# A change to a kernel

A Trainium2 kernel in Tile. Each change is traced through the code before it is run; then its result is given, and at the end why.

## The inputs

From the reference program:

~~~python
kernel_name = 'mk_gnn_preln_d4_gnn_r8_f90d67'
~~~

The reference program's inputs, by name, type and shape:

~~~text
x: float32 [6250, 128]
src: int32 [100000]
dst: int32 [100000]
edge_type_32: int32 [100000]
edge_weight1: float32 [100000, 1]
L0_gnn_W_fuse: float32 [128, 256]
L0_gnn_b_fuse: float32 [128]
L0_gnn_W_in: float32 [128, 128]
L0_gnn_b_in: float32 [128]
L0_gnn_complex_weight: float32 [65, 2]
L0_gnn_alpha: float32 []
L0_gnn_gamma: float32 [128]
L0_gnn_beta: float32 [128]
L1_gnn_weight: float32 [8, 128, 128]
L1_gnn_w_comp: float32 [32, 8]
L1_gnn_bias_param: float32 [128]
L2_gnn_W_gat: float32 [128, 128]
L2_gnn_att_src: float32 [8, 16]
L2_gnn_att_dst: float32 [8, 16]
L2_gnn_b_gat: float32 [128]
L2_gnn_W1: float32 [128, 512]
L2_gnn_b1: float32 [512]
L2_gnn_W2: float32 [512, 128]
L2_gnn_b2: float32 [128]
L2_gnn_ln1_g: float32 [128]
L2_gnn_ln1_b: float32 [128]
L2_gnn_ln2_g: float32 [128]
L2_gnn_ln2_b: float32 [128]
~~~

## The kernel

This version passes the check below. Parts that the changes do not touch are left out, as marked.

~~~python
from contextlib import ExitStack
import numpy as np
import concourse.bass as bass
import concourse.tile as tile
from concourse import mybir
from concourse._compat import with_exitstack
from concourse.masks import make_identity
F32 = mybir.dt.float32
I32 = mybir.dt.int32
BF16 = mybir.dt.bfloat16
F16 = mybir.dt.float16
AF = mybir.ActivationFunctionType
OP = mybir.AluOpType
AX = mybir.AxisListType
PSUM = bass.MemoryType.PSUM
DVE = mybir.EngineType.DVE
N = 6250
D = 128
E = 100000
P = 125
W = N // P
EC = E // P
CH = 128
# ... lines 24 to 27 left out
R = 32
B = 8
H = 8
C = D // H
FF = 512
FB = FF // D
NF = D // 2 + 1
D0 = D + 8
SW = D + H
# ... lines 37 to 41 left out
FP = 128
FW = 49
FN = FP * FW
GN = 4
GW = FP // GN
NG = FW * GW
GB = (NG + 127) // 128
RL = 16
GMAX = CH - RL + 1
OVR = 6256
EPAD = 512
HG = FW * GN
HB = 8
EP = 125
LL = 782
LP = 128
HALO = 40
LK = LL + HALO
LT = 16
RW = D + 2 * H
ZROW = LP * LK
DUMMY = LP * LL + HALO
BROWS = LP * (LL + 2)
BIG = 1e30
F32R = mybir.dt.float32r
F8 = mybir.dt.float8e4
MULTI = 15
GD = 4
GS = 7
DW = 42
DW0 = 36
LE = 114
LE0 = 216
# ... lines 75 to 79 left out
def general(ctx: ExitStack, tc: tile.TileContext, a: dict, out: bass.AP, ident):
    nc = tc.nc
    TT, TS, STT = nc.vector.tensor_tensor, nc.vector.tensor_scalar, nc.vector.scalar_tensor_tensor
    const = ctx.enter_context(tc.tile_pool(name="gconst", bufs=1))
    dram = ctx.enter_context(tc.tile_pool(name="gdram", bufs=1, space=bass.MemoryType.DRAM))
# ... lines 85 to 92 left out
    def nodes(table):
        return table.rearrange("(w p) d -> p w d", p=P)
    def layer_norm(pool, dst, src):
# ... lines 96 to 98 left out
        nc.vector.tensor_reduce(m, src, AX.X, OP.add)
        TS(m, m, 1.0 / D, None, op0=OP.mult)
        TT(dst, src, m[:, :, None].to_broadcast([P, W, D]), OP.subtract)
        nc.scalar.activation(sq, dst, AF.Square)
        nc.vector.tensor_reduce(v, sq, AX.X, OP.add)
        nc.scalar.activation(v, v, AF.Sqrt, bias=eps[:P], scale=1.0 / D)
        nc.vector.reciprocal(v, v)
        TT(dst, dst, v[:, :, None].to_broadcast([P, W, D]), OP.mult)
    def ln_relu(pool, dst, src):
        layer_norm(pool, dst, src)
        TS(dst, dst, 0.0, None, op0=OP.max)
    def bc_row(row):
        return row[:, None, :].to_broadcast([P, W, row.shape[-1]])
    def leaky(dst, z):
        STT(dst, z, NEG_SLOPE, z, op0=OP.mult, op1=OP.max)
    class Windows:
        def __getitem__(self, k):
            if k % LOADS == 0:
                _, self.values = nc.values_load_multi_w_load_instructions(
                    chunk_win[0:1, k:min(k + LOADS, NK)], engines=[DVE], min_val=0, max_val=W - 1,
                    skip_runtime_bounds_check_because="it counts at most W - 1 window ends")
            return self.values[k % LOADS]
    def gather(tile_, table, idx, k):
        nc.gpsimd.indirect_dma_start(
            out=tile_, out_offset=None, in_=table,
            in_offset=bass.IndirectOffsetOnAxis(ap=idx[:, k:k + 1], axis=0))
    def one_hot(pool, k, weight=None):
        s = pool.tile([CH, P], F32, name="one_hot")
        if weight is None:
# ... lines 128 to 134 left out
    def aggregate(acc, table, idx, width, weight=None, tag=""):
        wins = Windows()
        with tc.tile_pool(name=f"rows{tag}", bufs=12) as rp, tc.tile_pool(name=f"hot{tag}", bufs=6) as hp, \
                tc.tile_pool(name=f"agg_ps{tag}", bufs=6, space=PSUM) as ap:
            for k in range(NK):
                win = wins[k]
                rows = rp.tile([CH, width], F32, name="rows")
# ... lines 142 to 157 left out
    nc.gpsimd.iota(node_iota, pattern=[[1, P]], base=0, channel_multiplier=0,
                   allow_small_or_imprecise_dtypes=True)
# ... lines 160 to 169 left out
    table1 = dram.tile([N * R, D], F32, name="table1")
# ... lines 171 to 177 left out
    lp = early.enter_context(tc.tile_pool(name="l0", bufs=1))
# ... lines 179 to 182 left out
    with tc.tile_pool(name="sort", bufs=1) as sp, tc.tile_pool(name="sort2", bufs=2) as sp2, \
# ... lines 184 to 208 left out
        TS(win, dst_f, float(P), None, op0=OP.is_ge)
# ... lines 210 to 216 left out
        for w in range(W):
            hit = sp2.tile([P, EC], F32, name="hit")
            TS(hit, win, float(w), None, op0=OP.is_equal)
            run = sp2.tile([P, EC], F32, name="run")
# ... lines 221 to 224 left out
        before = sp.tile([P, P], F32, name="before")
        nc.gpsimd.memset(before, 1.0)
        nc.gpsimd.affine_select(before, before, pattern=[[1, P]], compare_op=OP.is_gt, fill=0.0,
                                base=0, channel_multiplier=-1)
        row_base = pp.tile([P, W], F32, name="row_base")
        nc.tensor.matmul(row_base, before, total, start=True, stop=True)
# ... lines 231 to 234 left out
        TS(n_chunk_i, n_chunk_i, 7, None, op0=OP.arith_shift_right)
# ... lines 236 to 240 left out
        base = sp.tile([P, W], F32, name="base")
# ... lines 242 to 252 left out
        TS(pos_i, pos_i, 7, None, op0=OP.arith_shift_right)
        row_i = sp.tile([P, EC], I32, name="row_i")
        STT(row_i, lane, float(NK), pos_i, op0=OP.mult, op1=OP.add)
# ... lines 256 to 261 left out
        with tc.tile_pool(name="prep", bufs=1) as qp, tc.tile_pool(name="prep_ps", bufs=1, space=PSUM) as pq:
# ... lines 263 to 309 left out
    with tc.tile_pool(name="slots_in", bufs=1) as sp:
# ... lines 311 to 313 left out
        nc.gpsimd.iota(chunk_iota, pattern=[[1, NK]], base=0, channel_multiplier=0,
                       allow_small_or_imprecise_dtypes=True)
# ... lines 316 to 325 left out
    with tc.tile_pool(name="l0b", bufs=1) as bp, tc.tile_pool(name="l0w", bufs=2) as wp:
# ... lines 327 to 330 left out
        TS(dinv, cnt, 1.0, None, op0=OP.add)
# ... lines 332 to 334 left out
        TS(rc, cnt, 1.0, None, op0=OP.max)
# ... lines 336 to 338 left out
        with tc.tile_pool(name="l0ps", bufs=2, space=PSUM) as pp:
# ... lines 340 to 361 left out
            for w0, n in blocks:
                cols = slice(w0 * P, (w0 + n) * P)
# ... lines 364 to 368 left out
    with tc.tile_pool(name="l1", bufs=1) as bp:
        acc = bp.tile([P, W, D], F32, name="acc1")
        with tc.tile_pool(name="l1h", bufs=1) as l1h, tc.tile_pool(name="l1w", bufs=2) as wp, \
# ... lines 372 to 391 left out
        aggregate(acc, table1, rel_idx, D, weight=norm, tag="1")
# ... lines 393 to 396 left out
    with tc.tile_pool(name="l2", bufs=1) as lp:
        h = lp.tile([P, W, D], F32, name="h2")
        acc = lp.tile([P, W, SW], F32, name="acc2")
        w1 = lp.tile([D, FF], F32, name="w1")
        nc.sync.dma_start(w1, a["L2_gnn_W1"])
        w2 = lp.tile([D, FB, D], F32, name="w2")
        nc.sync.dma_start(w2, a["L2_gnn_W2"].rearrange("(f p) d -> p f d", p=D))
        b1 = column(a["L2_gnn_b1"], D, FB)
        rows2 = {key: row_bcast(a[f"L2_gnn_{key}"], D)
                 for key in ("att_src", "att_dst", "b_gat", "b2", "ln1_g", "ln1_b", "ln2_g", "ln2_b")}
        with tc.tile_pool(name="l2a", bufs=1) as l2a:
# ... lines 408 to 413 left out
            with tc.tile_pool(name="l2h", bufs=1) as l2h, tc.tile_pool(name="l2w", bufs=2) as wp, \
# ... lines 415 to 443 left out
            with tc.tile_pool(name="mrows", bufs=12) as rp, tc.tile_pool(name="mhot", bufs=6) as hp, \
                    tc.tile_pool(name="mdiag", bufs=3) as dp, tc.tile_pool(name="mps", bufs=3, space=PSUM) as ap:
                for k in range(NK):
                    win = wins[k]
                    rows = rp.tile([CH, H], F32, name="mrow")
# ... lines 449 to 473 left out
        with tc.tile_pool(name="grows", bufs=12) as rp, tc.tile_pool(name="ghot", bufs=6) as hp, \
                tc.tile_pool(name="gsm", bufs=6) as sp, tc.tile_pool(name="gps", bufs=6, space=PSUM) as ap:
            for k in range(NK):
                win = wins[k]
                rows = rp.tile([CH, SW], F32, name="grow")
                ends = rp.tile([CH, 2 * H], F32, name="gend")
# ... lines 480 to 494 left out
        with tc.tile_pool(name="l2f", bufs=1) as fp, tc.tile_pool(name="l2fw", bufs=2) as wp, \
# ... lines 496 to 524 left out
    with tc.tile_pool(name="l3", bufs=1) as lp:
# ... lines 526 to 529 left out
        with tc.tile_pool(name="ln3", bufs=1) as lnp:
# ... lines 531 to 534 left out
        TS(h, h, ALPHA, None, op0=OP.mult)
# ... lines 536 to 546 left out
def fast(tc: tile.TileContext, a: dict, out: bass.AP, pre: dict):
    with ExitStack() as ctx:
        _fast(ctx, tc, a, out, pre)
def in_turn(n, *stages):
    for turn in range(n + len(stages) - 1):
        for at, stage in reversed(list(enumerate(stages))):
            if 0 <= turn - at < n:
                stage(turn - at)
def _fast(ctx, tc, a, out, pre):
    nc = tc.nc
    TT, TS, STT = nc.vector.tensor_tensor, nc.vector.tensor_scalar, nc.vector.scalar_tensor_tensor
    ident, eps, deg = pre["ident"], pre["eps"], pre["deg"]
    P, W = FP, FW
    const = ctx.enter_context(tc.tile_pool(name="fconst", bufs=1))
    dram = ctx.enter_context(tc.tile_pool(name="fdram", bufs=1, space=bass.MemoryType.DRAM))
    right = ExitStack()
    base = right.enter_context(tc.tile_pool(name="fbase", bufs=1, side="right"))
# ... lines 564 to 571 left out
    def nodes(table):
        return table.rearrange("(w p) d -> p w d", p=P)
# ... lines 574 to 577 left out
    def layer_norm(pool, dst, src, n, relu=False, scale=None):
# ... lines 579 to 588 left out
        if scale is not None:
            TT(v, v, scale, OP.mult)
        STT(m, mv[:, :n, 0], -1.0, v, op0=OP.mult, op1=OP.mult)
        for i in range(n):
            nc.scalar.activation(dst[:, i, :], src[:, i, :], AF.Relu if relu else AF.Identity,
                                 bias=m[:, i:i + 1], scale=v[:, i:i + 1])
    def bc_row(row, n):
        return row[:, None, :].to_broadcast([P, n, row.shape[-1]])
    def leaky(dst, z):
        STT(dst, z, NEG_SLOPE, z, op0=OP.mult, op1=OP.max)
    def gather(tile_, table, idx, k):
        nc.gpsimd.indirect_dma_start(
            out=tile_, out_offset=None, in_=table,
            in_offset=bass.IndirectOffsetOnAxis(ap=idx[:, k:k + 1], axis=0))
    def transposed(pp, sp, src, n, name):
        ps = pp.tile([D, 4, P], F32, name=f"{name}_ps")
        for i in range(n):
            nc.tensor.transpose(ps[:, i, :], src[:, i, :], ident)
        t = sp.tile([D, 4 * P], F32, name=name)
        nc.scalar.copy(t[:, :n * P], ps[:, :n, :].rearrange("d n p -> d (n p)"))
        return t
    def lanes(table):
        return table[0:ZROW].rearrange("(p k) d -> p k d", k=LK)
    dinv = const.tile([P, W], F32, name="fdinv")
    rc = const.tile([P, W], F32, name="frc")
    end_row = const.tile([P, W], I32, name="end_row")
    begin_row = const.tile([P, W], I32, name="begin_row")
    def list_end(name, w0, le):
        n = W - w0
        return dict(w0=w0, le=le, e0=E - LP * le, n=n, name=name,
                    src=const.tile([LP, le], I32, name=f"src_{name}"),
                    same=const.tile([LP, le], F32, name=f"same_{name}"),
                    end=const.tile([P, n], I32, name=f"end_{name}"),
                    carry=const.tile([P, n], I32, name=f"carry_{name}"),
                    scan=dram.tile([LP * le + 1, D], F32, name=f"scan_{name}"),
                    carried=dram.tile([LP + 1, D], F32, name=f"carried_{name}"))
    end0, end3 = list_end("e0", DW0, LE0), list_end("e3", DW, LE)
    table1 = dram.tile([FN * R, D], F32, name="ftable1")
    table2 = dram.tile([FN, SW], F32, name="ftable2")
    begins = dram.tile([BROWS, H], F32, name="begins")
    scan1 = dram.tile([ZROW + 1, D], F32, name="scan1")
    scan2 = dram.tile([ZROW + 1, RW], F32, name="scan2")
    x_kept = dram.tile([FN, D], F32, name="x_kept")
    z_at = [dram.tile([FN, D], F32, name=f"z_at{i}") for i in range(2)]
    z_first = dram.tile([FN, D], F32, name="z_first")
    h_rows = dram.tile([FN, D], F32, name="h_rows")
    adj = dram.tile([DW, P, W * P], F8, name="adj")
    long = base.tile([P, FN], F32, name="long")
    by_node = long.rearrange("p (w d) -> p w d", d=D)
    mid = ExitStack()
    x = mid.enter_context(tc.tile_pool(name="fxp", bufs=1, side="right")).tile([P, W, D], F32, name="fx")
    wr_stack = ExitStack()
    wr = wr_stack.enter_context(tc.tile_pool(name="fwr", bufs=1, side="right")).tile([D, R, D], F32, name="fwr")
    TS(dinv, deg, 1.0, None, op0=OP.add)
    nc.scalar.activation(dinv, dinv, AF.Sqrt)
    nc.vector.reciprocal(dinv, dinv)
    TS(rc, deg, 1.0, None, op0=OP.max)
    nc.vector.reciprocal(rc, rc)
    lists = ExitStack()
    late = lists.enter_context(tc.tile_pool(name="flate", bufs=1))
    src_l = late.tile([LP, LK], I32, name="lane_src")
    norm_l = late.tile([LP, LK], F32, name="lane_norm")
# ... lines 651 to 657 stand in the diff
    iota_v = keyp.tile([CH, HG, 2], BF16, name="iota_v")
    nc.gpsimd.iota(iota_v, pattern=[[1, HG], [0, 2]], base=0, channel_multiplier=0,
                   allow_small_or_imprecise_dtypes=True)
    lane_sum = keyp.tile([CH, DW * GW // 4], F32, name="lane_sum")
    key_v = keyp.tile([CH, GB * 128], BF16, name="key_v")
    key_s = keyp.tile([CH, GB * 128], BF16, name="key_s")
    w1t = keyp.tile([D, D], F32, name="fw1t")
    w2t = keyp.tile([D, D], F32, name="fw2t")
    bias0 = keyp.tile([D, 1], F32, name="fbias0")
# ... lines 667 to 673 left out
    with tc.tile_pool(name="csr_k", bufs=1) as sp, tc.tile_pool(name="csr_kps", bufs=2, space=PSUM) as pp2:
        gstart = sp.tile([128, GB], F32, name="p_gstart")
        nc.vector.memset(gstart, 0.0)
        whole = NG // 128
        nc.sync.dma_start(gstart[:, :whole], starts[0:whole * 128].rearrange("(b p) -> p b", p=128))
        nc.sync.dma_start(gstart[:NG - whole * 128, whole:], starts[whole * 128:NG].rearrange("(p o) -> p o", o=1))
        row_i = sp.tile([128, GB], I32, name="p_row")
        nc.vector.tensor_copy(row_i, gstart)
        TS(row_i, row_i, 4, None, op0=OP.arith_shift_right)
        got = sp.tile([128, GB, CH], I32, name="p_got")
# ... lines 684 to 688 left out
        nc.gpsimd.iota(first, pattern=[[128 * GN, GB]], base=0, channel_multiplier=GN,
                       allow_small_or_imprecise_dtypes=True)
        flat = got.rearrange("p b c -> p (b c)")
        cols = [128, GB, CH]
        t_i = sp.tile(cols, I32, name="p_ti")
        loc = sp.tile(cols, F32, name="p_loc")
        ok = sp.tile(cols, F32, name="p_ok")
        key = sp.tile(cols, F32, name="p_key")
        fl = lambda t: t.rearrange("p b c -> p (b c)")
        TS(fl(t_i), flat, 13, None, op0=OP.arith_shift_right)
        TT(loc, t_i, first[:, :, None].to_broadcast(cols), OP.subtract)
        TS(fl(ok), fl(loc), 0.0, None, op0=OP.is_ge)
        STT(fl(ok), fl(loc), float(GN), fl(ok), op0=OP.is_lt, op1=OP.mult)
        TS(fl(t_i), flat, 8191, None, op0=OP.bitwise_and)
        TS(fl(t_i), fl(t_i), 7, None, op0=OP.arith_shift_right)
        STT(fl(key), fl(t_i), float(GN), fl(loc), op0=OP.mult, op1=OP.add)
        STT(fl(key), fl(key), 1.0, fl(ok), op0=OP.add, op1=OP.mult)
# ... lines 706 to 708 left out
        for b0 in range(0, GB, 4):
            n = min(4, GB - b0)
            for t, to in ((key, key_v), (loc, key_s)):
# ... lines 712 to 714 left out
                nc.scalar.copy(to[:, b0 * 128:(b0 + n) * 128], ps[:, :n, :].rearrange("p b c -> p (b c)"))
    with tc.tile_pool(name="fwrb", bufs=2) as qp, tc.tile_pool(name="fwr_ps", bufs=2, space=PSUM) as pq:
# ... lines 717 to 725 left out
    with tc.tile_pool(name="fprep", bufs=1) as qp, tc.tile_pool(name="fprep_ps", bufs=1, space=PSUM) as pq:
# ... lines 727 to 743 left out
        TS(cw, cw, dft_s, None, op0=OP.mult)
# ... lines 745 to 757 left out
        STT(w1t, ws_ps, alpha, w1t, op0=OP.mult, op1=OP.add)
        bs_ps = pq.tile([D, 1], F32, name="bs_ps")
        nc.tensor.matmul(bs_ps, filt, b_in, start=True, stop=True)
        STT(bias0, bs_ps, alpha, b_fuse, op0=OP.mult, op1=OP.add)
    def lane_list(t, line):
        last = (LP - 1) * LL - HALO
# ... lines 764 to 769 left out
    def end_chores(sp, e):
        nc.vector.memset(e["same"][:, 0:1], 0.0)
        le, w0, n = e["le"], e["w0"], e["n"]
        TT(e["same"][:, 1:], e["dst"][:, 1:], e["dst"][:, :le - 1], OP.is_equal)
        edge = sp.tile([P, LP - 1], F32, name="edge")
        nc.gpsimd.iota(edge, pattern=[[le, LP - 1]], base=le, channel_multiplier=0,
                       allow_small_or_imprecise_dtypes=True)
        yield
        at = {}
        for key in ("last", "first"):
            t = sp.tile([P, W - DW0], F32, name=f"{key}_e")[:, :n]
            if key == "last":
                TS(t, pre["ends"][:, w0:], -1.0 - e["e0"], None, op0=OP.add)
            else:
                TT(t, pre["ends"][:, w0:], deg[:, w0:], OP.subtract)
                TS(t, t, -float(e["e0"]), None, op0=OP.add)
            lane = sp.tile([P, W - DW0], F32, name=f"lane_{key}")[:, :n]
            for i in range(0, n, 7):
                m = min(7, n - i)
                ge = sp.tile([P, 7, LP - 1], F32, name="ge")[:, :m, :]
                TT(ge, t[:, i:i + m, None].to_broadcast([P, m, LP - 1]),
                   edge[:, None, :].to_broadcast([P, m, LP - 1]), OP.is_ge)
                nc.vector.tensor_reduce(lane[:, i:i + m], ge, AX.X, OP.add)
                yield
            at[key] = t, lane
        t = at["last"][0]
        TS(t, t, -float(LP * le), None, op0=OP.add)
        TT(t, t, has[:, w0:], OP.mult)
        TS(e["end"], t, float(LP * le), None, op0=OP.add)
        t = at["first"][1]
        TT(t, at["last"][1], t, OP.is_gt)
        TT(e["carry"], t, at["last"][1], OP.mult)
        yield
    def load_lists(sp):
        for e in (end0, end3):
            e["dst"] = sp.tile([LP, e["le"]], I32, name=f"dst_{e['name']}")
            nc.sync.dma_start(e["src"], a["src"][e["e0"]:].rearrange("(p k) -> p k", k=e["le"]))
            nc.sync.dma_start(e["dst"], a["dst"][e["e0"]:].rearrange("(p k) -> p k", k=e["le"]))
        TS(has, deg, 0.5, None, op0=OP.is_gt)
    def chores(sp):
        typ_l = sp.tile([LP, LK], I32, name="lane_typ")
        for t, line, fill in ((dst_l, a["dst"], -1), (src_l, a["src"], 0), (typ_l, a["edge_type_32"], 0),
                              (norm_l, a["edge_weight1"], 0.0)):
            nc.gpsimd.memset(t, fill)
            lane_list(t, line)
        zero = sp.tile([LP, (LL + 2) * H // 16], F32, name="zero")
# ... lines 816 to 818 left out
        nc.scalar.dma_start(scan1[ZROW:ZROW + 1, :], zero[0:1, :D])
# ... lines 820 to 822 left out
        none = sp.tile([1, RW], F32, name="none")
        nc.vector.memset(none, 0.0)
        nc.vector.memset(none[:, SW:], -BIG)
        nc.scalar.dma_start(scan2[ZROW:ZROW + 1, :], none)
        yield
        yield from end_chores(sp, end0)
        STT(rel_l, src_l, float(R), typ_l, op0=OP.mult, op1=OP.add)
        nc.vector.memset(same[:, 0:1], 0.0)
        yield
        TT(same[:, 1:], dst_l[:, 1:], dst_l[:, :LK - 1], OP.is_equal)
        yield
        row = sp.tile([P, W], F32, name="row")
        TT(row, pre["ends"], deg, OP.subtract)
        TS(row, row, float(HALO - DUMMY), None, op0=OP.add)
        TT(row, row, has, OP.mult)
        TS(begin_row, row, float(DUMMY), None, op0=OP.add)
        yield
        last = sp.tile([P, W], F32, name="last")
        TS(last, pre["ends"], -1.0, None, op0=OP.add)
        bound = sp.tile([P, LP - 1], F32, name="bound")
        nc.gpsimd.iota(bound, pattern=[[LL, LP - 1]], base=LL, channel_multiplier=0,
                       allow_small_or_imprecise_dtypes=True)
        row = sp.tile([P, W], F32, name="row_e")
        for w0 in range(0, W, 7):
            ge = sp.tile([P, 7, LP - 1], F32, name="ge")
            TT(ge, last[:, w0:w0 + 7, None].to_broadcast([P, 7, LP - 1]),
               bound[:, None, :].to_broadcast([P, 7, LP - 1]), OP.is_ge)
            nc.vector.tensor_reduce(row[:, w0:w0 + 7], ge, AX.X, OP.add)
            yield
        STT(row, row, float(HALO), last, op0=OP.mult, op1=OP.add)
        TS(row, row, float(HALO - ZROW), None, op0=OP.add)
        TT(row, row, has, OP.mult)
        TS(end_row, row, float(ZROW), None, op0=OP.add)
        yield
        yield from end_chores(sp, end3)
    def collect(pool, e, k, table, lc, tiles, name):
        tiles[k] = pool.tile([LP, lc, D], F32, name=name)
        for t in range(lc):
            gather(tiles[k][:, t, :], table, e["src"], k * lc + t)
    def run_on(e, k, lc, tiles):
        for t in range(lc):
            col = k * lc + t
            if col:
                prev = tiles[k][:, t - 1, :] if t else tiles[k - 1][:, lc - 1, :]
                STT(tiles[k][:, t, :], prev, e["same"][:, col:col + 1], tiles[k][:, t, :], op0=OP.mult, op1=OP.add)
# ... lines 868 to 871 left out
    def pairs(hot, keys, g, iota):
        shape = list(hot.shape)
        k = keys[:, g:g + HB].rearrange("p (a b) -> p a b", b=2)
        TT(hot, k[:, :, None, :].to_broadcast(shape), iota[:, None, :, :].to_broadcast(shape), OP.is_equal)
    hot = {}
    def counted(w, q, stag, bh, bps):
# ... lines 878 to 889 left out
        nc.scalar.activation(stag[:, :, at:at + 4 * GN].rearrange("p s (g d) -> p g s d", g=4),
                             ps[:, :, :HG].rearrange("p g (s d) -> p g s d", d=GN), AF.Copy,
# ... lines 892 to 899 left out
    with tc.tile_pool(name="bxs", bufs=1) as bx, tc.tile_pool(name="bps", bufs=2, space=PSUM) as bps, \
            tc.tile_pool(name="dps", bufs=2, space=PSUM) as dps, \
            tc.tile_pool(name="ops", bufs=1, space=PSUM) as ops, ExitStack() as building:
# ... lines 903 to 908 left out
        def parted(b):
# ... lines 910 to 914 left out
            nc.scalar.copy(to[:, :, 0, :], h)
            TT(r1, h, to[:, :, 0, :], OP.subtract)
            nc.scalar.copy(to[:, :, 1, :], r1)
# ... lines 918 to 923 left out
        with tc.tile_pool(name="bsp0", bufs=2) as bsp:
# ... lines 925 to 932 left out
        def fused(b, agg):
# ... lines 934 to 937 left out
            cols = long[:, w0 * P:(w0 + n) * P]
# ... lines 939 to 952 left out
        ends = {}
# ... lines 954 to 1004 left out
        for _ in between:
# ... lines 1006 to 1017 left out
    with tc.tile_pool(name="fl1w", bufs=2) as wp, tc.tile_pool(name="fl1hr", bufs=3) as hp, \
# ... lines 1019 to 1021 left out
        rows_of = table1.rearrange("(w p r) d -> w p r d", p=P, r=R)
        h1, ht1 = {}, {}
        def gelu_back(b):
            w0, n = blocks[b]
            cols = slice(w0 * P, (w0 + n) * P)
            nc.scalar.activation(long[:, cols], long[:, cols], AF.Gelu, bias=sh, scale=sc)
# ... lines 1028 to 1037 left out
        def matrix_rest():
            for w in range(DW0, DW):
                stag = bst.tile([P, W, P], F8, name="stag1")
                for q in range(GW // 4):
                    counted(w, q, stag, bh, bps)
                    yield
                put_matrix(w, stag, bst)
        rest = matrix_rest()
        def relations(b):
            w0, n = blocks[b]
            for i in range(n):
                next(rest, None)
                hr = hp.tile([P, R, D], F32, name="hr")
                for q in range(R // 4):
# ... lines 1052 to 1056 left out
                    else:
                        nc.scalar.copy(hr[:, 4 * q:4 * q + 4, :], ps)
                nc.sync.dma_start(rows_of[w0 + i], hr)
        in_turn(NB, gelu_back, norm1, turn1, relations)
        for _ in rest:
            pass
        most = wp.tile([CH, 1], F32, name="most", bufs=1)
        nc.vector.tensor_reduce(most, lane_sum, AX.X, OP.max)
        most_t = pp.tile([P, 4, D], F32, name="back", bufs=2)[0:1, 0, :]
        nc.tensor.transpose(most_t, most, ident)
        most_1 = wp.tile([1, 1], F32, name="most_1", bufs=1)
        nc.vector.tensor_reduce(most_1, most_t, AX.X, OP.max)
        TS(pre["redo"], most_1, float(MULTI) + 0.5, None, op0=OP.is_gt)
    wr_stack.close()
    early.close()
    late2 = lists.enter_context(tc.tile_pool(name="flate2", bufs=1))
    cut = late2.tile([LP, NT, LT + 1], F32, name="cut")
# ... lines 1074 to 1104 stand in the diff
    hw = l2p.tile([P, W, SW], F32, name="hw")
    a_d = l2p.tile([P, W, H], F32, name="a_d")
    own = l2p.tile([P, W, H], F32, name="own")
    w1 = l2p.tile([D, FF], F32, name="w1")
    nc.sync.dma_start(w1, a["L2_gnn_W1"])
    w2 = l2p.tile([D, FB, D], F32, name="w2")
    nc.sync.dma_start(w2, a["L2_gnn_W2"].rearrange("(f p) d -> p f d", p=D))
    b1 = column(a["L2_gnn_b1"], D, FB)
    b2 = column(a["L2_gnn_b2"], D)
    ln1 = l2p.tile([D, 2], F32, name="ln1")
    for i, key in enumerate(("ln1_g", "ln1_b")):
        nc.scalar.dma_start(ln1[:, i:i + 1], a[f"L2_gnn_{key}"].rearrange("(p o) -> p o", o=1))
    rows2 = {key: row_bcast(a[f"L2_gnn_{key}"], D, pool=l2p)
             for key in ("att_src", "att_dst", "b_gat", "ln2_g", "ln2_b")}
    wg = l2p.tile([D, SW + H], F32, name="wg")
    nc.sync.dma_start(wg[:, :D], a["L2_gnn_W_gat"])
    with tc.tile_pool(name="fl2w", bufs=2) as wp, tc.tile_pool(name="fl2ps", bufs=2, space=PSUM) as pp:
        for i, att in enumerate(("att_src", "att_dst")):
            prod = wp.tile([D, D], F32, name="prod")
            TT(prod, wg[:, :D], rows2[att], OP.mult)
            nc.vector.tensor_reduce(wg[:, D + i * H:D + (i + 1) * H], prod.rearrange("p (h c) -> p h c", h=H),
                                    AX.X, OP.add)
        got, ht2 = {}, {}
        def take1(b):
            w0, n = blocks[b]
            got[b] = wp.tile([P, 4, D], F32, name="got1", bufs=4)
            for i in range(n):
                gather(got[b][:, i, :], scan1, end_row, w0 + i)
        def end1(b):
# ... lines 1134 to 1137 left out
            STT(xb, g.rearrange("p w d -> p (w d)"), 0.0, xb, op0=OP.max, op1=OP.add)
# ... lines 1139 to 1144 left out
        def rows_2(b):
            w0, n = blocks[b]
            ps = pp.tile([P, 4, 256], F32, name="hw_ps")
            for i in range(n):
                nc.tensor.matmul(ps[:, i, :SW + H], ht2[b][:, i * P:(i + 1) * P], wg, start=True, stop=True)
            nc.scalar.copy(hw[:, w0:w0 + n, :], ps[:, :n, :SW])
            nc.vector.tensor_copy(a_d[:, w0:w0 + n, :], ps[:, :n, SW:SW + H])
            nc.sync.dma_start(nodes(table2)[:, w0:w0 + n, :], hw[:, w0:w0 + n, :])
        def scatter_2(b):
            w0, n = blocks[b]
            for w in range(w0, w0 + n):
                st = nc.gpsimd.indirect_dma_start(
                    out=begins, out_offset=bass.IndirectOffsetOnAxis(ap=begin_row[:, w:w + 1], axis=0),
                    in_=a_d[:, w, :], in_offset=None)
                tc.declare_no_dep(st.ins, group="begin", reason="rows differ")
                tc.add_to_no_dep_group("begin", st.ins)
        in_turn(NB, take1, end1, norm2, turn2, rows_2, scatter_2)
    with tc.tile_pool(name="fl2d", bufs=1) as l2d, tc.tile_pool(name="fl2r", bufs=4) as rp, \
            tc.tile_pool(name="fl2s", bufs=3) as sp:
        ad_l = l2d.tile([LP, LK, H], F32, name="ad_l")
        nc.sync.dma_start(ad_l, bass.AP(tensor=begins.tensor, offset=begins.offset,
# ... lines 1166 to 1193 stand in the diff
            nc.vector.tensor_copy(top, up[:, :, 1:n + 1].rearrange("p h t -> p t h"))
            step = 1
            while step < n:
                far = sp.tile([LP, LT, H], F32, name="far2")
                TT(far[:, :n - step], top[:, step:], reach[step][:, k0:k0 + n - step, None].to_broadcast(
                    [LP, n - step, H]), OP.add)
                TT(top[:, :n - step], top[:, :n - step], far[:, :n - step], OP.max)
                step *= 2
            z = sp.tile([LP, LT, H], F32, name="z2")[:, :n, :]
            TT(z, zt[:, :, 1:n + 1].rearrange("p h t -> p t h"), top, OP.subtract)
            nc.scalar.activation(rows[:, :n, D:SW], z, AF.Exp)
            for t in range(n):
# ... lines 1206 to 1227 stand in the diff
        TT(x, x, bc_row(rows2["ln2_b"], W), OP.add)
    lists.close()
    last = ExitStack()
    parts = [last.enter_context(tc.tile_pool(name="fl3x0", bufs=1)).tile([P, W, 2, D], F32R, name="xr0")]
    with tc.tile_pool(name="fl2f", bufs=2) as fp, tc.tile_pool(name="fl2fps", bufs=1, space=PSUM) as pp, \
            tc.tile_pool(name="fl2fps2", bufs=2, space=PSUM) as pp2:
        got, fac, h1, ht3, ffs, us, z0 = ({} for _ in range(7))
        shape4 = lambda n: [P, n, H, C]
        def take2(b):
            w0, n = blocks[b]
            got[b] = fp.tile([P, 4, RW], F32, name="got2", bufs=3)
            for i in range(n):
                gather(got[b][:, i, :], scan2, end_row, w0 + i)
        def weigh(b):
            w0, n = blocks[b]
            g, o = got[b][:, :n, :], own[:, w0:w0 + n, :]
            f = fac[b] = fp.tile([P, 2, 4, H], F32, name="fac")[:, :, :n, :]
            top = fp.tile([P, 4, H], F32, name="top")[:, :n, :]
            TT(top, o, g[:, :, SW:], OP.max)
            TT(f[:, 0], g[:, :, SW:], top, OP.subtract)
            TT(f[:, 1], o, top, OP.subtract)
            nc.scalar.activation(f, f, AF.Exp)
            TT(top, g[:, :, D:SW], f[:, 0], OP.mult)
            TT(top, top, f[:, 1], OP.add)
            nc.vector.reciprocal(top, top)
            TT(f, f, top[:, None, :, :].to_broadcast([P, 2, n, H]), OP.mult)
        def attend(b):
            w0, n = blocks[b]
            f = fac[b]
            u = us[b] = fp.tile([P, 4, D], F32, name="u")[:, :n, :]
            v = fp.tile([P, 4, D], F32, name="v")[:, :n, :]
            for dst, src, i in ((u, got[b][:, :n, :D], 0), (v, hw[:, w0:w0 + n, :D], 1)):
                TT(dst.rearrange("p w (h c) -> p w h c", h=H), src.rearrange("p w (h c) -> p w h c", h=H),
                   f[:, i, :, :, None].to_broadcast(shape4(n)), OP.mult)
            TT(u, u, v, OP.add)
            TT(u, u, by_node[:, w0:w0 + n, :], OP.add)
        def norm3(b):
            n = blocks[b][1]
            h1[b] = fp.tile([P, 4, D], F32, name="h1g")[:, :n, :]
            layer_norm(fp, h1[b], us[b], n)
        def inner(b):
# ... lines 1269 to 1272 left out
            ht = ht3[b] = fp.tile([D, 4 * P], F32, name="ht3")
            nc.scalar.activation(ht[:, :n * P], ps[:, :n, :].rearrange("d n p -> d (n p)"), AF.Identity,
                                 bias=ln1[:, 1:2], scale=ln1[:, 0:1])
            ff = ffs[b] = fp.tile([D, FB, 4 * P], F32, name="ff")
            for f in range(FB):
                ps = pp2.tile([D, 4 * P], F32, name="ff_ps")
                nc.tensor.matmul(ps[:, :n * P], w1[:, f * D:(f + 1) * D], ht[:, :n * P], start=True, stop=True)
                nc.scalar.activation(ff[:, f, :n * P], ps[:, :n * P], AF.Relu, bias=b1[:, f:f + 1])
        def outer(b):
            n = blocks[b][1]
            po = pp2.tile([D, 4 * P], F32, name="fo_ps")
            for f in range(FB):
                nc.tensor.matmul(po[:, :n * P], w2[:, f, :], ffs[b][:, f, :n * P], start=(f == 0), stop=(f == FB - 1))
            ut = fp.tile([D, 4 * P], F32, name="u2t")
            STT(ut[:, :n * P], po[:, :n * P], b2, ht3[b][:, :n * P], op0=OP.add, op1=OP.add)
# ... lines 1288 to 1290 left out
        def norm4(b):
            w0, n = blocks[b]
            t = fp.tile([P, 4, D], F32, name="n4")[:, :n, :]
            layer_norm(fp, t, us[b], n)
            TT(t, t, bc_row(rows2["ln2_g"], n), OP.mult)
# ... lines 1296 to 1321 left out
    parts.append(last.enter_context(tc.tile_pool(name="fl3x1", bufs=1)).tile([P, W, 2, D], F32R, name="xr1"))
    ap, cp, yp, sp, rp, ep = (last.enter_context(tc.tile_pool(name=f"fl3{k}", bufs=n))
# ... lines 1324 to 1331 left out
    def rows_behind(time, step, w0, n, at):
# ... lines 1333 to 1341 left out
        def scale():
# ... lines 1343 to 1351 left out
        def keep():
            if out_at:
                for i in range(n):
                    nc.scalar.activation(at["z"][:, i, :], at["z"][:, i, :], AF.Relu,
                                         scale=back[:, w0 + i:w0 + i + 1])
# ... lines 1357 to 1384 left out
        (w0, nd), (s0, s1) = groups[key[1]], cuts[key[1]][key[2]:key[2] + 2]
        return w0, nd, s0, s1 - s0
    def load(key):
        w0, nd, s0, ns = shape_of(key)
# ... lines 1389 to 1392 left out
        w0, nd, s0, ns = shape_of(key)
# ... lines 1394 to 1403 left out
        w0, nd, s0, ns = shape_of(key)
# ... lines 1405 to 1411 left out
    def evict(g, at):
        cols = slice(0, groups[g][1] * P)
# ... lines 1414 to 1431 left out
    pace, behind, late = 2.75, 6.2, 2
    for step in range(K_STEPS):
        for at, (g, c) in enumerate(order):
# ... lines 1435 to 1439 left out
            if c == len(cuts[g]) - 2:
                state = {}
# ... lines 1442 to 1452 left out
        state = {}
# ... lines 1454 to 1458 left out
        for _, _, do, args in sorted(plan, key=lambda p: p[:2]):
# ... lines 1460 to 1462 left out
def gnn4_kernel(ctx: ExitStack, tc: tile.TileContext, a: dict, out: bass.AP):
    nc = tc.nc
    TT, TS, STT = nc.vector.tensor_tensor, nc.vector.tensor_scalar, nc.vector.scalar_tensor_tensor
    const = ctx.enter_context(tc.tile_pool(name="pre", bufs=1))
    dram = ctx.enter_context(tc.tile_pool(name="pre_dram", bufs=1, space=bass.MemoryType.DRAM))
# ... lines 1468 to 1472 left out
    ends = const.tile([FP, FW], F32, name="ends")
    iota_s = const.tile([CH, FP, 2], BF16, name="iota_s")
    nc.gpsimd.iota(iota_s, pattern=[[1, FP], [0, 2]], base=0, channel_multiplier=0,
                   allow_small_or_imprecise_dtypes=True)
# ... lines 1477 to 1481 left out
    with tc.tile_pool(name="csr", bufs=1) as sp, tc.tile_pool(name="csr2", bufs=4) as sp2, \
# ... lines 1483 to 1494 left out
        TS(pk, dst_i, 13, None, op0=OP.logical_shift_left)
# ... lines 1496 to 1508 left out
        TS(part_i, dst_i, 7, None, op0=OP.arith_shift_right)
# ... lines 1510 to 1531 left out
        run = sp.tile([FW, FP], F32, name="p_run")
        nc.vector.tensor_tensor_scan(run, ones, cnt, 0.0, op0=OP.mult, op1=OP.add)
        before = sp.tile([FW, FW], F32, name="p_before")
        nc.gpsimd.memset(before, 1.0)
        nc.gpsimd.affine_select(before, before, pattern=[[1, FW]], compare_op=OP.is_gt, fill=0.0,
                                base=0, channel_multiplier=-1)
        base_ps = pp2.tile([FW, 1], F32, name="p_ps")
        nc.tensor.matmul(base_ps, before, run[:, FP - 1:FP], start=True, stop=True)
        base = sp.tile([FW, 1], F32, name="p_base")
        nc.vector.tensor_copy(base, base_ps)
        end = sp.tile([FW, FP], F32, name="p_end")
        TS(end, run, base, None, op0=OP.add)
# ... lines 1544 to 1551 left out
        TS(gs, gs, base, None, op0=OP.add)
# ... lines 1553 to 1561 left out
        for w, e0 in ((DW, E - LP * LE0 - 0.5), (DW0, -1.0)):
            nc.gpsimd.affine_select(least, least, pattern=[[0, 1]], compare_op=OP.is_ge, fill=e0,
                                    base=-w, channel_multiplier=1)
# ... lines 1565 to 1575 left out
        TS(flag, worst, 0.5, None, op0=OP.is_lt)
        TS(redo, worst, 0.5, None, op0=OP.is_ge)
    _, (go,) = nc.values_load_multi_w_load_instructions(
        flag[0:1, 0:1], engines=list(ENGINES), min_val=0, max_val=1,
        skip_runtime_bounds_check_because="it is a comparison's result")
    pre = dict(ident=ident, eps=eps, deg=deg, ends=ends, iota_s=iota_s, overlap=overlap, starts=starts, redo=redo)
    with tc.If(go):
        fast(tc, a, out, pre)
    _, (again,) = nc.values_load_multi_w_load_instructions(
        redo[0:1, 0:1], engines=list(ENGINES), min_val=0, max_val=1,
        skip_runtime_bounds_check_because="it is a comparison's result")
# ... lines 1587 to 1594 left out
def _dft_constants():
# ... lines 1596 to 1599 left out
    scale = np.full((NF, 1), 2.0 / D)
    scale[[0, NF - 1]] = 1.0 / D
    return np.stack([np.cos(angle), s], axis=1).astype(np.float32), scale.astype(np.float32)
def build(arrays_in):
# ... lines 1604 to 1606 left out
    dft, scale = _dft_constants()
# ... lines 1608 to 1621 left out
~~~

## The check

Each version is built for the chip and then run in the instruction-level simulator with its race detector on. The run must end, and the outputs must be finite and agree with the reference within bounds. A version can fail by a data race, a semaphore race, a deadlock, NaN or inf, wrong values, a read of memory that it has not written, or a refusal by the build. The simulator fills memory that was never written with NaN and refuses most reads of bytes that still belong to an earlier tile. Tile gives a tile its slot at its first write; tiles of one tag take their slots in the order in which the code first writes them, while other ready work may be reordered; a deadlock over slots is found when the kernel is built.

## Change 1, to the kernel above

~~~diff
--- before.py
+++ after.py
@@ -651,7 +651,8 @@
     rel_l = late.tile([LP, LK], I32, name="rel_l")
     same = late.tile([LP, LK], F32, name="same")
     dst_l = late.tile([LP, LK], I32, name="lane_dst")
-    NT = (LK + LT - 1) // LT
+    spans = [(HALO, LL % LT)] * (LL % LT > 0) + [(k, LT) for k in range(HALO + LL % LT, LK, LT)]
+    NT, KEPT = len(spans), -(-HALO // LT)
     early = ExitStack()
     keyp = early.enter_context(tc.tile_pool(name="keys", bufs=1))
     iota_s, overlap, starts = pre["iota_s"], pre["overlap"], pre["starts"]
@@ -1074,31 +1075,45 @@
     reach = {step: late2.tile([LP, LK], F32, name=f"reach{step}") for step in (1, 2, 4, 8)}
     def reaches():
         nc.gpsimd.memset(cut, -BIG)
-        whole = LK // LT
-        TS(cut[:, :whole, 1:], same[:, :whole * LT].rearrange("p (a t) -> p a t", t=LT), BIG, -BIG,
-           op0=OP.mult, op1=OP.add)
-        TS(cut[:, whole, 1:1 + LK - whole * LT], same[:, whole * LT:], BIG, -BIG, op0=OP.mult, op1=OP.add)
+        (k0, n), (k1, _) = spans[:2]
+        TS(cut[:, 0, 1:1 + n], same[:, k0:k1], BIG, -BIG, op0=OP.mult, op1=OP.add)
+        TS(cut[:, 1:, 1:], same[:, k1:].rearrange("p (a t) -> p a t", t=LT), BIG, -BIG, op0=OP.mult, op1=OP.add)
         for step, t in reach.items():
             TT(t[:, :LK - step], dst_l[:, step:], dst_l[:, :LK - step], OP.is_equal)
             yield
             TS(t[:, :LK - step], t[:, :LK - step], BIG, -BIG, op0=OP.mult, op1=OP.add)
             yield
-    with tc.tile_pool(name="fl1r", bufs=4) as rp:
-        before = None
+    with tc.tile_pool(name="fl1r", bufs=4) as rp, tc.tile_pool(name="fl1k", bufs=1) as kp:
         between = reaches()
-        for k0 in range(0, LK, LT):
-            n = min(LT, LK - k0)
-            rows = rp.tile([LP, LT, D], F32, name="rows1")
+        def scaled_rows(pool, k0, n, name):
+            rows = pool.tile([LP, LT, D], F32, name=name)
             for t in range(n):
-                k = k0 + t
-                gather(rows[:, t, :], table1, rel_l, k)
-                nc.scalar.activation(rows[:, t, :], rows[:, t, :], AF.Copy, scale=norm_l[:, k:k + 1])
-                if k:
-                    prev = rows[:, t - 1, :] if t else before[:, LT - 1, :]
-                    STT(rows[:, t, :], prev, same[:, k:k + 1], rows[:, t, :], op0=OP.mult, op1=OP.add)
-            before = rows
+                gather(rows[:, t, :], table1, rel_l, k0 + t)
+                nc.scalar.activation(rows[:, t, :], rows[:, t, :], AF.Copy, scale=norm_l[:, k0 + t:k0 + t + 1])
+            return rows
+        kept, at_end = {}, None
+        for i in range(NT - KEPT, NT):
+            k0, n = spans[i]
+            kept[i] = scaled_rows(kp, k0, n, f"kept1_{i}")
+            for t in range(n):
+                sum_ = rp.tile([LP, D], F32, name="end1")
+                if at_end is None:
+                    nc.vector.tensor_copy(sum_, kept[i][:, t, :])
+                else:
+                    STT(sum_, at_end, same[:, k0 + t:k0 + t + 1], kept[i][:, t, :], op0=OP.mult, op1=OP.add)
+                at_end = sum_
+        begin = kp.tile([LP, D], F32, name="begin1")
+        nc.vector.memset(begin[0:1, :], 0.0)
+        nc.sync.dma_start(begin[1:, :], at_end[:LP - 1, :])
+        before = begin
+        for i, (k0, n) in enumerate(spans):
+            rows = kept[i] if i in kept else scaled_rows(rp, k0, n, "rows1")
+            for t in range(n):
+                STT(rows[:, t, :], rows[:, t - 1, :] if t else before, same[:, k0 + t:k0 + t + 1], rows[:, t, :],
+                    op0=OP.mult, op1=OP.add)
+            before = rows[:, n - 1, :]
             nc.sync.dma_start(lanes(scan1)[:, k0:k0 + n, :], rows[:, :n, :])
-            if k0 >= 4 * LT:
+            if i >= 8:
                 next(between, None)
     l2 = ExitStack()
     l2p = l2.enter_context(tc.tile_pool(name="fl2", bufs=1, side="right"))
@@ -1166,28 +1181,28 @@
                                         ap=[[LL * H, LP], [1, LK * H]]))
         for hd in range(H):
             nc.vector.tensor_tensor_scan(ad_l[:, :, hd], same, ad_l[:, :, hd], 0.0, op0=OP.mult, op1=OP.add)
-        before = up = None
-        for k0 in range(0, LK, LT):
-            n = min(LT, LK - k0)
-            ks = slice(k0, k0 + n)
-            rows = rp.tile([LP, LT, RW], F32, name="rows2")
+        def fetched(pool, i, name):
+            k0, n = spans[i]
+            rows = pool.tile([LP, LT, RW], F32, name=name)
             for t in range(n):
                 gather(rows[:, t, :SW], table2, src_l, k0 + t)
+            return rows
+        def run(i, rows, top_before, before):
+            k0, n = spans[i]
+            ks = slice(k0, k0 + n)
             by_head = lambda t: t[:, :H * (n + 1)].rearrange("p (h t) -> p h t", h=H)
             cut_h = sp.tile([LP, H * (LT + 1)], F32, name="cut2")
-            nc.scalar.copy(by_head(cut_h), cut[:, k0 // LT, None, :n + 1].to_broadcast([LP, H, n + 1]))
+            nc.scalar.copy(by_head(cut_h), cut[:, i, None, :n + 1].to_broadcast([LP, H, n + 1]))
             zt_flat = sp.tile([LP, H * (LT + 1)], F32, name="zt2")
             zt = by_head(zt_flat)
-            if k0:
-                nc.vector.tensor_copy(zt[:, :, 0], up[:, :, LT])
+            if before is None:
+                nc.vector.memset(zt[:, :, 0], -BIG)
             else:
-                nc.vector.memset(zt[:, :, 0], -BIG)
+                nc.vector.tensor_copy(zt[:, :, 0], top_before)
             TT(zt[:, :, 1:1 + n].rearrange("p h t -> p t h"), rows[:, :n, D:SW], ad_l[:, ks, :], OP.add)
             leaky(zt[:, :, 1:1 + n], zt[:, :, 1:1 + n])
-            top_before = up
             up_flat = sp.tile([LP, H * (LT + 1)], F32, name="up2")
-            cols = slice(0, H * (n + 1))
-            nc.vector.tensor_tensor_scan(up_flat[:, cols], cut_h[:, cols], zt_flat[:, cols], -BIG,
+            nc.vector.tensor_tensor_scan(up_flat[:, :H * (n + 1)], cut_h[:, :H * (n + 1)], zt_flat[:, :H * (n + 1)], -BIG,
                                          op0=OP.add, op1=OP.max)
             up = by_head(up_flat)
             top = rows[:, :n, SW:]
@@ -1206,22 +1221,38 @@
                 TT(rows[:, t, :D].rearrange("p (h c) -> p h c", h=H),
                    rows[:, t, :D].rearrange("p (h c) -> p h c", h=H),
                    rows[:, t, D:SW, None].to_broadcast([LP, H, C]), OP.mult)
-            if k0:
+            if before is not None:
                 less = sp.tile([LP, H], F32, name="less2")
-                TS(less, top_before[:, :, LT], cut[:, k0 // LT, 1:2], None, op0=OP.add)
+                TS(less, top_before, cut[:, i, 1:2], None, op0=OP.add)
                 TT(less, less, top[:, 0, :], OP.subtract)
                 nc.scalar.activation(less, less, AF.Exp)
                 carry = sp.tile([LP, SW], F32, name="carry2")
-                TT(carry[:, :D].rearrange("p (h c) -> p h c", h=H),
-                   before[:, LT - 1, :D].rearrange("p (h c) -> p h c", h=H),
+                TT(carry[:, :D].rearrange("p (h c) -> p h c", h=H), before[:, :D].rearrange("p (h c) -> p h c", h=H),
                    less[:, :, None].to_broadcast([LP, H, C]), OP.mult)
-                TT(carry[:, D:], before[:, LT - 1, D:SW], less, OP.mult)
+                TT(carry[:, D:], before[:, D:], less, OP.mult)
                 TT(rows[:, 0, :SW], rows[:, 0, :SW], carry, OP.add)
             for t in range(1, n):
                 STT(rows[:, t, :SW], rows[:, t - 1, :SW], same[:, k0 + t:k0 + t + 1], rows[:, t, :SW],
                     op0=OP.mult, op1=OP.add)
-            before = rows
-            nc.sync.dma_start(lanes(scan2)[:, ks, :], rows[:, :n, :])
+            return up[:, :, n], rows[:, n - 1, :SW]
+        kept, state = {}, (None, None)
+        for i in range(NT - KEPT, NT):
+            kept[i] = fetched(l2d, i, f"kept2_{i}")
+            rows = rp.tile([LP, LT, RW], F32, name="rows2")
+            nc.scalar.copy(rows[:, :, :SW], kept[i][:, :, :SW])
+            state = run(i, rows, *state)
+        begin = l2d.tile([LP, RW], F32, name="begin2")
+        nc.vector.memset(begin[0:1, :SW], 0.0)
+        nc.vector.memset(begin[0:1, SW:], -BIG)
+        nc.sync.dma_start(begin[1:, :SW], state[1][:LP - 1, :])
+        end_top = l2d.tile([LP, H], F32, name="end_top")
+        nc.vector.tensor_copy(end_top, state[0])
+        nc.sync.dma_start(begin[1:, SW:SW + H], end_top[:LP - 1, :])
+        state = begin[:, SW:SW + H], begin[:, :SW]
+        for i, (k0, n) in enumerate(spans):
+            rows = kept[i] if i in kept else fetched(rp, i, "rows2")
+            state = run(i, rows, *state)
+            nc.sync.dma_start(lanes(scan2)[:, k0:k0 + n, :], rows[:, :n, :])
         TT(own, hw[:, :, D:], a_d, OP.add)
         leaky(own, own)
         TT(by_node, by_node, bc_row(rows2["b_gat"], W), OP.add)
~~~

### Trace

1. The hunks in order.
 - Hunk 1: `NT` becomes `len(spans)` and `KEPT` is new. No buffer is touched directly.
 - Hunk 2: `cut` is refilled per span. Pool `fl1k` is added with tags `kept1_46..48` and `begin1`, and tag `end1` joins `fl1r`. The `scan1` writes cover only columns 40 to 821.
 - Hunk 3: `fetched` and `run` replace the loop body, and `cut` is indexed by `i`.
 - Hunk 4: `kept2_46..48`, `begin2` and `end_top` are added in `fl2d`, with a first pass over copies in `rows2`. The `scan2` writes cover columns 40 to 821.
 - No PSUM bank and no manual semaphore is changed.

2. Spans. `LL % LT` = 782 - 768 = 14, so the first span is (40, 14). `range(54, 822, 16)` gives 48 spans, from (54, 16) to (806, 16), so `NT` = 49. `KEPT` = ceil(40/16) = 3, giving i = 46, 47, 48 with k0 = 774, 790, 806. These hold 48 columns, at least the 40 that the halo gave. A run that the old halo covered is covered by the kept columns.

3. `cut`. Its shape is [128, 49, 17].
 - `cut[:, 0, 1:15]` takes `same[:, 40:54]`, 14 against 14.
 - `cut[:, 1:, 1:]` is 48 x 16 and `same[:, 54:]` is 768 columns, so the counts agree.
 - Slot 0 of every row keeps -BIG from the memset.
 - `reaches` has 8 yields. `i >= 8` gives 41 calls, enough to finish it.

4. Are the unwritten columns 0 to 39 of `scan1` and `scan2` read? `end_row` for a node with edges is lane*40 + last + 40. With lane*822 as the row base, that is column last - lane*782 + 40, at least 40. A node without edges reads `ZROW`, which `scan1[ZROW:ZROW + 1, :]` and its `scan2` twin write. No unwritten row is fetched.

5. Layer 1 by hand.
 - First kept trip: `at_end` is None, so `end1` is a copy of column 774. Then 47 STT steps alternate through 4 slots, each reading only its predecessor.
 - `begin1` row 0 is memset, and rows 1 to 127 come from `at_end[:LP - 1, :]` by DMA. All 128 rows are written before `before` is read.
 - Main loop: at i = 0, t = 0 the previous row is `begin` with `same[:, 40:41]`. At i = 1 it is `rows[:, 13, :]`. At i = 46 the kept tile is still unsummed, because the first pass wrote only `end1`, so the in-place sum is done once.
 - Lane 0 has zeros before it. The values hold.

6. Layer 2 by hand.
 - The first kept trip has `before` None, so `zt[:, :, 0]` is -BIG and no carry is added. Trip 47 uses `up[:, :, 16]` and row 15.
 - The copies protect `kept2` from the in-place scaling of the first pass. `rows[:, :, SW:]` of the copy is written through `top` before it is read.
 - In the second pass `top_before` is `begin[:, 136:144]`, inside RW = 144, and both DMAs and memsets fill it. For n = 14 the reach step 8 uses 6 columns.
 - At the first column the scan gives max(-BIG + -BIG, top_before), which is finite. `less` is `exp` of a value near -1e30 where the run is cut, which is 0.

7. Slots. `rows2` has 4 buffers. Each `run` needs the current tile and the row of the one before. `up2` has 3 and one predecessor is held. No cycle appears. The second pass takes `kept2` tiles without asking `rp` for slots.

8. Operands. The new partition-offset destinations `begin[1:, ...]` are written by DMA only, and the memsets start at partition 0. The ScalarE copies read and write SBUF. All are legal.

9. Is there room while `fl1k` is open? It adds 3 x 8192 + 512 bytes and `end1` adds 2048. The large live printed tiles are `late` and `late2` at 33024, `long` and `x` at 50176, `rows1` at 32768 and these 27136. That is about 143 KB, well below the limit.

10. Is there room in `fl2d`? Per partition, padded to 32 bytes:
 - `late` has 5 tiles of 822 x 4, 3296 each: 16480.
 - `late2` has `cut` at 3360 and 4 `reach` tiles at 3296: 16544.
 - `long` is 6272 x 4 = 25088 and `x` is 49 x 128 x 4 = 25088. Both are live, since `TT(by_node, ...)` and `TT(x, x, ...)` come after the loop.
 - `l2p` has `hw` 26656, `a_d` and `own` 3136, `w1` and `w2` 4096, `ln1` 32, five row tiles 2560 and `wg` 576: 37056.
 - `fl2d` has `ad_l` 822 x 8 x 4 = 26304, `kept2` 3 x 9216 = 27648, `begin2` 576 and `end_top` 32: 54560.
 - `fl2r` has 4 x 16 x 144 x 4 = 36864.
 - `fl2s` has 3 x (3 x 544 + 2 x 512 + 32 + 544) = 9696.

11. The sum is 16480 + 16544 + 50176 + 37056 + 54560 + 36864 + 9696 = 221376. The Trainium skill's page SBUF — State Buffer gives 224 KiB active less 16 KiB of descriptor scratch, about 208 KiB or 212992 bytes. The printed tiles exceed that by 8384 bytes. `fconst` adds at least 3.7 KB more (`src_e0`, `same_e0` and so on), and the `pre` pool adds `ident` and `iota_s`.

12. Does anything close before this point? `wr_stack.close()` and `early.close()` are already excluded. `lists.close()` comes only after the loop, and `l2p` is used later through `hw`. The same total before the change is 221376 - 28256 + 192 (the larger `cut`) = 193312, which fits with the constants added. So the growth of `fl2d` is what crosses the line. Every counted pool is open at once, and no reordering frees one.

13. Weighing. The recurrence, indices, begin rows and slot turnover hold on paper. The certain obstacle is space: about 221 KB of printed tiles plus several KB of constants against about 213 KB, met when the pools are placed, before any simulation. The forecast is a refusal by the build for lack of SBUF. The remaining doubt is the builder's exact usable size, since a limit of the full 224 KiB would just admit it.

Verdict before the run: the build refuses it (chance of passing: 25 in 100).

### Result

The version was refused by the build.

~~~text
ValueError: Not enough space for pool "fl2r" with 36 kb per partition, max_allocated=0 in MemoryType.SB. There was 30.46875 kb per partition left
  Pool allocated at kernel.py:1177
  line 1650, in kernel: nc, arrays = build(inputs)
  line 1646, in build: gnn4_kernel(tc, args, out)
~~~

## Trying a fix

Steps 10 to 12 found it: `fl2d` grew by `kept2`, `begin2` and `end_top`. `fl2r`, 36 KiB for four `rows2` tiles, finds 30.46875 KiB, and `fl2s` still needs 9.46875, so 15 KiB must go. Two `rows2` buffers fewer give 18 and keep the change.

~~~diff
--- before.py
+++ after.py
@@ -1175,5 +1175,5 @@
                 tc.add_to_no_dep_group("begin", st.ins)
         in_turn(NB, take1, end1, norm2, turn2, rows_2, scatter_2)
-    with tc.tile_pool(name="fl2d", bufs=1) as l2d, tc.tile_pool(name="fl2r", bufs=4) as rp, \
+    with tc.tile_pool(name="fl2d", bufs=1) as l2d, tc.tile_pool(name="fl2r", bufs=2) as rp, \
             tc.tile_pool(name="fl2s", bufs=3) as sp:
         ad_l = l2d.tile([LP, LK, H], F32, name="ad_l")
~~~

`fl2r` shrinks to 18 KiB, which leaves 12.46875 KiB, and `fl2s` takes 9.46875 of it, so 3 KiB stay free. The new risk is slot turnover. `run` reads its own `rows2` tile and the last row of the one before, and a third tile needs only those finished readers and the store of the oldest, so two slots should not deadlock. A value fault or race hidden by the refusal remains possible. Chance of passing: 83 in 100.

The patched version passed the check.

The run confirms that with two `rows2` buffers both pools fit, and that two slots bring no deadlock or race; the patched version was not run on a chip. The patch cures the fault for the check and keeps the whole change. It gives up how far gathers may run ahead. Freeing `norm_l`, `rel_l` and `dst_l` before `fl2` and loading `w1` and `w2` later would give 13984 bytes, 1376 too few alone.

## Why change 1 failed

The message shows that a pool must fit in what the pools open at that point leave of each partition, however the work is ordered. The Trainium skill's page SBUF — State Buffer gives what a partition can hold. Before the change, `fl2d` held only `ad_l`, so `fl2r` with four buffers and `fl2s` both fitted beside the lists, `long`, `x` and `fl2`.

On a chip. The build refuses this version, so no program exists and nothing reaches a chip.

The trace in hindsight. Steps 10 to 12 decided it, and they hold.

The tiles counted before `fl2r` come to 174816 bytes. With the 31200 left, a limit of about 212,800 leaves about 6,800 for `fconst`, `pre` and the small columns, which agrees with step 11's allowance for constants. The result settles step 13's doubt, since a limit of 229376 would have admitted the kernel on that count. Step 12's remark that the old total fits with constants rested partly on left-out constant tiles; the passing kernel confirms it.

Steps 2 to 8, on the recurrence and slots, could not be tested in the refused version. The patched version keeps those lines and passed the check, which supports them; step 7's four `rows2` buffers are two there.

To carry over. When a change keeps extra tiles in a pool that is open late in a kernel, add up every pool still open at that point in padded bytes, including lists from earlier phases, weights loaded ahead of use and every buffer of a rotating pool, and compare with about 208 KiB per partition.
